# A change to a kernel

A Trainium2 kernel in Tile. Each change is traced through the code before it is run; then its result is given, and at the end why.

## The inputs

From the reference program:

~~~python
kernel_name = 'mk_xattn_seq_d4_seqx_r4_3fb1d8'
~~~

The reference program's inputs, by name, type and shape:

~~~text
x: float32 [16, 100, 512]
ctx_2048: float32 [16, 361, 512]
mask_Bx1xSxS2_ff0: float32 [16, 1, 100, 361]
mask_BxS2_bf1: bool [16, 361]
L0_xattn_Wq: float32 [512, 512]
L0_xattn_bq: float32 [512]
L0_xattn_Wk: float32 [512, 128]
L0_xattn_bk: float32 [128]
L0_xattn_Wv: float32 [512, 128]
L0_xattn_bv: float32 [128]
L0_xattn_Wo: float32 [512, 512]
L0_xattn_bo: float32 [512]
L0_xattn_gamma: float32 [512]
L0_xattn_beta: float32 [512]
L1_xattn_ln1_w: float32 [512]
L1_xattn_ln1_b: float32 [512]
L1_xattn_ln2_w: float32 [512]
L1_xattn_ln2_b: float32 [512]
L1_xattn_maa_x: float32 [512]
L1_xattn_maa_w1: float32 [512, 160]
L1_xattn_maa_w2: float32 [5, 32, 512]
L1_xattn_maa_stack: float32 [1, 5, 512]
L1_xattn_time_decay: float32 [512]
L1_xattn_td_w1: float32 [512, 64]
L1_xattn_td_w2: float32 [64, 512]
L1_xattn_u: float32 [32, 16, 1]
L1_xattn_Wr: float32 [512, 512]
L1_xattn_Wk: float32 [512, 512]
L1_xattn_Wv: float32 [512, 512]
L1_xattn_Wg: float32 [512, 512]
L1_xattn_Wo: float32 [512, 512]
L1_xattn_gn_w: float32 [512]
L1_xattn_gn_b: float32 [512]
L1_xattn_ffn_maa_k: float32 [512]
L1_xattn_ffn_maa_r: float32 [512]
L1_xattn_Wfk: float32 [512, 512]
L1_xattn_Wfr: float32 [512, 512]
L1_xattn_Wfv: float32 [512, 512]
L2_xattn_ln1_w: float32 [512]
L2_xattn_ln1_b: float32 [512]
L2_xattn_q_w: float32 [512, 512]
L2_xattn_q_b: float32 [512]
L2_xattn_k_w: float32 [512, 512]
L2_xattn_k_b: float32 [512]
L2_xattn_v_w: float32 [512, 512]
L2_xattn_v_b: float32 [512]
L2_xattn_cproj_w: float32 [512, 512]
L2_xattn_cproj_b: float32 [512]
L2_xattn_ln2_w: float32 [512]
L2_xattn_ln2_b: float32 [512]
L2_xattn_fc_w: float32 [512, 2048]
L2_xattn_fc_b: float32 [2048]
L2_xattn_proj_w: float32 [2048, 512]
L2_xattn_proj_b: float32 [512]
L3_xattn_ln1_w: float32 [512]
L3_xattn_ln1_b: float32 [512]
L3_xattn_ln2_w: float32 [512]
L3_xattn_ln2_b: float32 [512]
L3_xattn_maa_x: float32 [512]
L3_xattn_maa_w1: float32 [512, 160]
L3_xattn_maa_w2: float32 [5, 32, 512]
L3_xattn_maa_stack: float32 [1, 5, 512]
L3_xattn_time_decay: float32 [512]
L3_xattn_td_w1: float32 [512, 64]
L3_xattn_td_w2: float32 [64, 512]
L3_xattn_u: float32 [32, 16, 1]
L3_xattn_Wr: float32 [512, 512]
L3_xattn_Wk: float32 [512, 512]
L3_xattn_Wv: float32 [512, 512]
L3_xattn_Wg: float32 [512, 512]
L3_xattn_Wo: float32 [512, 512]
L3_xattn_gn_w: float32 [512]
L3_xattn_gn_b: float32 [512]
L3_xattn_ffn_maa_k: float32 [512]
L3_xattn_ffn_maa_r: float32 [512]
L3_xattn_Wfk: float32 [512, 512]
L3_xattn_Wfr: float32 [512, 512]
L3_xattn_Wfv: float32 [512, 512]
~~~

## The kernel

This version passes the check below. Parts that the changes do not touch are left out, as marked.

~~~python
from contextlib import ExitStack
from itertools import cycle
import concourse.bass as bass
import concourse.tile as tile
from concourse import mybir
from concourse.masks import make_identity
from concourse._compat import with_exitstack
F32 = mybir.dt.float32
U8 = mybir.dt.uint8
AF = mybir.ActivationFunctionType
ALU = mybir.AluOpType
AX = mybir.AxisListType
B, L, E, S2 = 16, 100, 512, 361
NC = E // 128
G = 4
NG = B // G
T = G * L
FLT_MAX = 3.4028234663852886e38
KW = 121
KEYS = ((0, 121), (240, 121), (121, 119))
BURST = (3, 2, 1, 0)
RWKV_VECS = [
    "ln1_w", "ln1_b", "ln2_w", "ln2_b", "maa_x", "stack0", "stack1", "stack2", "stack3", "stack4",
    "time_decay", "u", "gn_w", "gn_b", "ffn_maa_k", "ffn_maa_r",
]
L2_VECS = ["ln1_w", "ln1_b", "ln2_w", "ln2_b", "q_b", "k_b", "v_b"]
@with_exitstack
def xattn_sequence(ctx: ExitStack, tc: tile.TileContext, d: dict, out: bass.AP):
    nc = tc.nc
    PSUM = bass.MemoryType.PSUM
    const = ctx.enter_context(tc.tile_pool(name="const", bufs=1))
    xpool = ctx.enter_context(tc.tile_pool(name="xres", bufs=1))
    wring = ctx.enter_context(tc.tile_pool(name="wring", bufs=5))
    def psum_bank(es, name, bufs):
        pool = es.enter_context(tc.tile_pool(name=name, bufs=bufs, space=PSUM))
        return lambda n: pool.tile([128, 512], F32, tag="mm", name=n)
    def psum_ring(es, name, n):
        pool = es.enter_context(tc.tile_pool(name=name, bufs=1, space=PSUM))
        turns = cycle([pool.tile([128, 512], F32, name=f"{name}{i}") for i in range(n)])
        return lambda: next(turns)
    def load_w(src, name):
        t = wring.tile([128, NC, 512], F32, tag="w", name=name)
        nc.sync.dma_start(out=t, in_=src.rearrange("(c p) n -> p c n", p=128))
        return t
    def project(ps, lhs, rhs, n=NC):
        for c in range(n):
# ... lines 47 to 52 stand in the diff
        pin(nc.tensor.transpose(out, in_, ident))
    def project_pinned(ps, lhs, rhs, n=NC):
        for c in range(n):
            mm(out=ps, lhsT=lhs(c), rhs=rhs(c), start=(c == 0), stop=(c == n - 1))
    class Filler:
        def __init__(self):
            self.pieces, self.later, self.open, self.closed = [], [], None, None
        def add(self, us, slot, fn, then=None, delay=1, chain=None):
            self.pieces.append((us, slot, fn, then, delay, chain))
        def total(self):
            return sum(p[0] for p in self.pieces)
        def run(self, slot, us):
            self.slot = slot
            for item in [i for i in self.later if i[0] <= slot]:
                self.later.remove(item)
                item[1]()
            while us > 0:
                may = [p for p in self.pieces if p[1] <= slot and (p[5] in (None, self.open) or not self.open)]
                free = [p for p in may if not p[5] or p[5] is self.open or self.closed != slot]
                piece = next(iter(free + may), None)
                if piece is None:
                    return us
                self.take(piece)
                us -= piece[0]
            return us
        def take(self, piece):
            self.pieces.remove(piece)
            _, _, fn, then, delay, chain = piece
            fn()
            if chain:
                self.open = chain if any(p[5] == chain for p in self.pieces) else None
                self.closed = None if self.open else self.slot
            if then and delay:
                self.later.append((self.slot + delay, then))
            elif then:
                then()
        def close(self):
            while self.open:
                self.take(next(p for p in self.pieces if p[5] == self.open))
        def carry(self, slots):
            self.pieces = [(us, s - slots, *rest) for us, s, *rest in self.pieces]
            self.later = [(s - slots, fn) for s, fn in self.later]
            self.closed = None if self.closed is None else self.closed - slots
        def drain(self):
            while self.pieces or self.later:
                self.run(1 << 20, 1e9)
    ident = const.tile([128, 128], F32, name="ident")
    make_identity(nc, ident)
    mhalf = const.tile([128, G], F32, name="mhalf")
    nc.gpsimd.memset(mhalf, -0.5)
# ... lines 103 to 119 stand in the diff
        mv, rstd = ln_stats(pool, rows, eps, name)
        xn = []
        for i in range(G):
            t = pool.tile([L, E], F32, tag="xn", bufs=G + 1, name=f"xn_{name}_{i}")
            nc.vector.tensor_scalar(
                t, rows[i], mv[:, i, 0:1], rstd[:, i : i + 1], ALU.subtract, ALU.mult
            )
            xn.append(t)
        for c in range(NC):
            ps = bank(f"lnT_{name}_{c}")
            for i in range(G):
                nc.tensor.transpose(
                    ps[:, i * L : (i + 1) * L], xn[i][:, c * 128 : (c + 1) * 128], ident[:L, :L]
                )
            nc.scalar.activation(
                dst(c), ps[:, :T].rearrange("p (b t) -> p b t", t=L), AF.Identity,
                bias=bb[:, c : c + 1], scale=w[:, c : c + 1],
            )
    def layer0(next_weights):
        with ExitStack() as es:
            one = es.enter_context(tc.tile_pool(name="l0_one", bufs=1))
            two = es.enter_context(tc.tile_pool(name="l0_two", bufs=2))
            score = psum_ring(es, "l0_sc", 6)
            ps_acc = es.enter_context(tc.tile_pool(name="l0_acc", bufs=1, space=PSUM))
            ps_misc = es.enter_context(tc.tile_pool(name="l0_misc", bufs=1, space=PSUM))
            bank = lambda name: ps_misc.tile([128, 512], F32, tag="m", name=name)
            wk = one.tile([128, NC, 128], F32, name="l0_wk")
            wv = one.tile([128, NC, 128], F32, name="l0_wv")
            vec = one.tile([128, 6], F32, name="l0_vec")
            bq, bk, bv = vec[:, 0:4], vec[:, 4:5], vec[:, 5:6]
            rows = one.tile([L, 3, E], F32, name="l0_rows")
            par01 = one.tile([128, 2], F32, name="l0_par")
            bqs = one.tile([128, 4], F32, name="l0_bqs")
            kb = one.tile([128, 2], F32, name="l0_kb")
            i32 = ident.rearrange("p (r s) -> p s r", s=32)
            msel = one.tile([128, 2, KW], F32, name="l0_msel")
            osel = one.tile([KW, 8, 32], F32, name="l0_osel")
            rsel = one.tile([128, 4, 128], F32, name="l0_rsel")
            vzs = [one.tile([KW, 3, 2, 128], F32, name=f"vz{i}") for i in range(2)]
            nms = [one.tile([L, 4, 128], F32, name=f"nm{i}") for i in range(2)]
            live, qzs, xTs, last = {}, {}, {}, {}
            def load(b):
                ct = two.tile([128, NC, S2], F32, tag="ct", name=f"ct_{b}")
                nc.sync.dma_start(
                    out=ct,
                    in_=d["ctxT"][:, b * S2 : (b + 1) * S2].rearrange("(c p) s -> p c s", p=128),
                )
                mask = two.tile([L, S2], F32, tag="mask", bufs=3, name=f"mask_{b}")
                nc.sync.dma_start(out=mask, in_=d["mask0"][b])
                nc.sync.dma_start(out=xb[b], in_=d["x"][b])
                live[b] = {"ct": ct, "mask": mask}
            def load_x(g):
                xTs[g] = two.tile([128, NC, T], F32, tag="xT", bufs=1, name=f"xT_{g}")
                nc.sync.dma_start(
                    out=xTs[g],
                    in_=d["xT"][:, g * T : (g + 1) * T].rearrange("(c p) t -> p c t", p=128),
                )
            def chain(fill, us, slot, ps, lhs, rhs, then, n=NC, delay=1):
                bank_of = []
                key = object()
                def step(c):
                    if c == 0:
                        bank_of.append(ps())
                    mm(out=bank_of[0][1], lhsT=lhs(c), rhs=rhs(c), start=(c == 0), stop=(c == n - 1))
                for c in range(n):
                    last = c == n - 1
                    fill.add(
                        us, slot, lambda c=c: step(c), (lambda: then(bank_of[0][0])) if last else None, delay,
                        key,
                    )
            def queries(fill, g, q, slot=0):
                def ps():
                    if q == 0:
                        qzs[g] = two.tile([128, G, T], F32, tag="qz", name=f"qz_{g}")
# ... lines 194 to 200 stand in the diff
                    fill, 0.7, slot, ps, lambda c: wq[:, c, q * 128 : (q + 1) * 128],
                    lambda c: xTs[g][:, c, :], then, delay=0,
                )
            def keys(fill, b, slot=0):
                def ps():
                    live[b]["kz"] = two.tile([128, 2, S2], F32, tag="kz", bufs=3, name=f"kz_{b}")
                    t = bank(f"k_{b}")
# ... lines 208 to 214 stand in the diff
                chain(
                    fill, 0.63, slot, ps, lambda c: wk[:, c, :], lambda c: live[b]["ct"][:, c, :], then,
                    delay=0,
                )
            def values(fill, b, slot=0):
                vb = []
                key = object()
                def step(j):
                    if j == 0:
                        vb.append(bank(f"v_{b}"))
                    k0 = KEYS[j][0]
                    project_pinned(
                        vb[0][:KW, j * 128 : (j + 1) * 128],
                        lambda c: live[b]["ct"][:, c, k0 : k0 + KW], lambda c: wv[:, c, :],
                    )
                def then():
# ... lines 231 to 237 stand in the diff
                mt = []
                def step():
                    mt.append(bank(f"mT_{b}"))
                    for j, (k0, _) in enumerate(KEYS):
                        turn(mt[0][:KW, j * L : (j + 1) * L], live[b]["mask"][:, k0 : k0 + KW], ident[:L, :L])
# ... lines 243 to 249 stand in the diff
                mask, kz = live[b]["mask"], live[b]["kz"]
                nm, qz = nms[b % 2], qzs[b // G]
                sl = slice(b % G * L, (b % G + 1) * L)
                ss = [score() for r in range(4)]
                for r in BURST:
                    rs = slice(32 * r, 32 * r + 32)
                    mm(
                        out=ss[r][:L, :S2], lhsT=qz[rs, q, sl], rhs=kz[rs, par, :],
                        start=True, stop=True,
                    )
# ... lines 260 to 266 stand in the diff
            def turn_maxima(b):
                ps = bank(f"nmT_{b}")
# ... lines 269 to 277 stand in the diff
                sl = slice(b % G * L, (b % G + 1) * L)
                pt = t["pt"][k] = two.tile([KW, 4, T], F32, tag="pt", bufs=7, name=f"pt0_{b}_{k}")
                st = [score() for r in range(4)]
                for r in BURST:
                    rs = slice(32 * r, 32 * r + 32)
                    mm(
                        out=st[r][:KW, :T], lhsT=t["kz"][rs, par, k0 : k0 + KW],
                        rhs=qzs[b // G][rs, :, sl], start=True, stop=False,
                    )
                for r in range(4):
                    rs = slice(32 * r, 32 * r + 32)
                    mm(
                        out=st[r][:KW, :T], lhsT=msel[rs, par, :], rhs=t["nx"][rs, :],
# ... lines 291 to 309 stand in the diff
                def step():
                    if k == 0:
                        live[b]["acc"] = ps_acc.tile([128, 512], F32, tag="acc", name=f"acc_{b}")
                    for r in range(4):
                        rs = slice(32 * r, 32 * r + 32)
                        mm(
                            out=live[b]["acc"][rs, :T], lhsT=vzs[b % 2][:n, j, par, rs],
                            rhs=live[b]["pt"][k][:n, r, :], start=(k == 0), stop=(k == 5),
                        )
                fill.add(0.8, slot, step)
            def sums(fill, b, par, slot):
                def step(q):
                    for r in range(4):
                        rs = slice(32 * r, 32 * r + 32)
                        mm(
                            out=live[b]["acc"][rs, T : T + L], lhsT=osel[:, 4 * par + q, :],
                            rhs=live[b]["pa"][par][:, r, q * L : (q + 1) * L],
                            start=(par == 0 and q == 0), stop=(par == 1 and q == 3),
                        )
# ... lines 329 to 337 stand in the diff
                    )
            def divide(fill, b, slot):
                rb = []
                def step():
                    rb.append(bank(f"rb_{b}"))
                    for q in range(4):
                        mm(
                            out=rb[0][:, q * L : (q + 1) * L], lhsT=rsel[:, q, :], rhs=live[b]["rinv"],
                            start=True, stop=True,
# ... lines 347 to 353 stand in the diff
                def ps():
                    t = bank(f"o0_{b}")
# ... lines 356 to 371 stand in the diff
                    lambda q: wo[:, q, :], then,
                )
            nc.sync.dma_start(out=wk, in_=d["L0_Wk"].rearrange("(c p) n -> p c n", p=128))
            load(0)
            nc.sync.dma_start(out=vec, in_=d["L0_vec"])
            wq = load_w(d["L0_Wq"], "l0_wq")
            load_x(0)
            nc.sync.dma_start(out=wv, in_=d["L0_Wv"].rearrange("(c p) n -> p c n", p=128))
            load(1)
# ... lines 381 to 401 stand in the diff
                queries(fill, 0, q)
            fill.drain()
            turn_mask(fill, 0)
            values(fill, 0)
            keys(fill, 1)
            turn_mask(fill, 1)
            values(fill, 1)
            share = fill.total() / 7
            for x in range(8):
                maxima(0, x)
                fill.run(x, share)
# ... lines 413 to 419 stand in the diff
                g, bi = b // G, b % G
                if more2:
# ... lines 422 to 428 stand in the diff
                if more2:
                    keys(fill, b + 2)
                if prev:
                    sums(fill, b - 1, 1, 3)
                if more and prev:
                    values(fill, b + 1, 2)
                if more2:
                    turn_mask(fill, b + 2, 4)
                if prev:
                    divide(fill, b - 1, 5)
                attend(fill, b, 0, 6)
                if prev:
                    output(fill, b - 1, 8)
                for k in range(1, 5):
                    attend(fill, b, k, 2 * k + 5)
                if bi < 3 and g + 1 < NG:
                    for q in ((0, 1), (2,), (3,))[bi]:
                        queries(fill, g + 1, q, 4)
# ... lines 447 to 454 stand in the diff
                        fill.close()
                        turn_maxima(b)
                    due = fill.run(slot, due + share)
                fill.carry(len(ORDER))
                if b == 1:
                    next_weights()
            attend(fill, B - 1, 5, 0)
            sums(fill, B - 1, 0, 0)
            sums(fill, B - 1, 1, 0)
            divide(fill, B - 1, 1)
            output(fill, B - 1, 2)
            for slot in range(8):
                fill.run(slot, 100.0)
            fill.drain()
    def rwkv_vecs(pool, n):
        t = pool.tile([128, len(RWKV_VECS), NC], F32, tag="vec", name=f"vec_{n}")
        nc.sync.dma_start(out=t, in_=d[f"L{n}_vec"])
        return {k: t[:, i, :] for i, k in enumerate(RWKV_VECS)}
    def time_mix(n, ws, next_weights):
        with ExitStack() as es:
            one = es.enter_context(tc.tile_pool(name=f"l{n}a_one", bufs=1))
            two = es.enter_context(tc.tile_pool(name=f"l{n}a_two", bufs=2))
            dram = es.enter_context(
                tc.tile_pool(name=f"l{n}a_dram", bufs=2, space=bass.MemoryType.DRAM)
            )
            ps_vb = es.enter_context(tc.tile_pool(name=f"l{n}a_vb", bufs=2, space=PSUM))
            ps_acc = es.enter_context(tc.tile_pool(name=f"l{n}a_acc", bufs=1, space=PSUM))
            mm_tile = psum_bank(es, f"l{n}a_mm", 3)
            vec = rwkv_vecs(one, n)
            w1 = one.tile([128, NC, 160], F32, name="maa_w1")
            nc.sync.dma_start(out=w1, in_=d[f"L{n}_maa_w1"].rearrange("(c p) n -> p c n", p=128))
            w2a = one.tile([128, E], F32, name="maa_w2a")
            nc.sync.dma_start(out=w2a, in_=d[f"L{n}_maa_w2"][0:128, :])
            w2b = one.tile([32, E], F32, name="maa_w2b")
            nc.sync.dma_start(out=w2b, in_=d[f"L{n}_maa_w2"][128:160, :])
            td1 = one.tile([128, NC, 64], F32, name="td_w1")
            nc.sync.dma_start(out=td1, in_=d[f"L{n}_td_w1"].rearrange("(c p) n -> p c n", p=128))
            td2 = one.tile([64, E], F32, name="td_w2")
            nc.sync.dma_start(out=td2, in_=d[f"L{n}_td_w2"])
            st01 = one.tile([128, NC, B, 2], F32, name="st01")
            nc.sync.dma_start(out=st01, in_=d["st01"])
# ... lines 496 to 501 left out
            nc.vector.tensor_scalar(gwb[:, 0, :], vec["gn_w"], 0.5, None, ALU.mult)
            nc.vector.tensor_scalar(gwb[:, 1, :], vec["gn_b"], 0.5, None, ALU.mult)
            eps = one.tile([128, 1], F32, name="eps")
            nc.gpsimd.memset(eps, 1e-5)
            ones = one.tile([128, 128], F32, name="ones")
            nc.vector.tensor_copy(
                ones.rearrange("p (h i) -> p h i", i=16),
                heads8[:, :, None].to_broadcast([128, 8, 16]),
            )
            mean = one.tile([128, 128], F32, name="mean")
            nc.vector.tensor_scalar(mean, ones, 1.0 / 16, None, ALU.mult)
            fold = one.tile([128, 32], F32, name="fold")
            nc.vector.tensor_reduce(fold, ident.rearrange("p (r s) -> p s r", s=32), AX.X, ALU.add)
            sel = one.tile([128, 16, 32], F32, name="sel")
            for j in range(16):
                nc.vector.tensor_copy(
                    sel[:, j, :].rearrange("p (h i) -> p h i", i=16),
                    fold.rearrange("p (h j) -> p h j", j=16)[:, :, j : j + 1].to_broadcast([128, 2, 16]),
# ... lines 520 to 528 left out
            for r in range(4):
# ... lines 530 to 538 left out
                nc.scalar.copy(s0r[:, r].rearrange("p c g b -> p (c g b)"), ps[:, : NC * 64])
# ... lines 540 to 542 left out
            def projections(g):
# ... lines 544 to 552 left out
                rows = [xb[g * G + i] for i in range(G)]
                mv, rstd = ln_stats(two, rows, 1e-5, f"a{nm}")
                xn = []
                for i in range(G):
                    t = two.tile([L, E], F32, tag="xn", bufs=G, name=f"xn_a{nm}_{i}")
                    nc.vector.tensor_scalar(
                        t, rows[i], mv[:, i, 0:1], rstd[:, i : i + 1], ALU.subtract, ALU.mult
                    )
                    xn.append(t)
# ... lines 562 to 565 left out
                for c in range(NC):
# ... lines 567 to 578 left out
                    nc.vector.scalar_tensor_tensor(
                        steps(xm[:, c, :]), steps(sx[:, c, :]), vec["maa_x"][:, c : c + 1], xa(c),
                        ALU.mult, ALU.add,
# ... lines 582 to 591 left out
                def mixed(f, c):
# ... lines 593 to 602 left out
                    nc.vector.scalar_tensor_tensor(
                        tm, ps[:, :T], vec[f"stack{f}"][:, c : c + 1], sx[:, c, :], ALU.add, ALU.mult
                    )
                    nc.gpsimd.tensor_tensor(steps(xjs[f][:, c, :]), steps(tm), xa(c), ALU.add)
# ... lines 607 to 618 left out
                for co in range(NC):
                    nc.scalar.copy(k[:, co, :], linear(0, ws["Wk"], co, "k"))
# ... lines 621 to 635 left out
                for co in range(NC):
# ... lines 637 to 641 left out
                    nc.scalar.activation(
                        ew, ps[:, :T], AF.Exp, bias=vec["time_decay"][:, co : co + 1], scale=1.0
# ... lines 644 to 646 left out
                    nc.scalar.activation(steps(wd)[:, :, 1:L], steps(ew)[:, :, 0 : L - 1], AF.Exp, scale=-1.0)
                    store("w", co, wd)
                    yield 0.7
                for co in range(NC):
                    nc.scalar.copy(v[:, co, :], linear(2, ws["Wv"], co, "v"))
# ... lines 652 to 655 left out
                for co in range(NC):
                    r = stage(f"r_{nm}_{co}")
                    nc.scalar.copy(r, linear(3, ws["Wr"], co, "r"))
# ... lines 659 to 662 left out
                    nc.vector.scalar_tensor_tensor(
                        ruk, r, vec["u"][:, co : co + 1], k[:, co, :], ALU.mult, ALU.mult
# ... lines 665 to 669 left out
                    nc.vector.tensor_tensor(og, ps[:, :T], v[:, co, :], ALU.mult)
                    store("o", co, og)
                    yield 0.7
                for co in range(NC):
# ... lines 674 to 677 left out
                    nc.vector.scalar_tensor_tensor(g2, th, 1.0, ps, ALU.add, ALU.mult)
                    store("g", co, g2)
                    yield 2.8
            def recurrence(g, after):
# ... lines 682 to 685 left out
                def norm(c):
                    og = ogs[c]
                    nc.vector.tensor_tensor(og, accs[c][:, :T], og, ALU.add)
# ... lines 689 to 698 left out
                    nc.scalar.activation(sd, ps[:, :T], AF.Sqrt, bias=eps, scale=1.0)
                    nc.vector.reciprocal(sd, sd)
                    nc.gpsimd.tensor_tensor(og, og, sd, ALU.mult)
                    nc.vector.tensor_scalar(
                        og, og, gwb[:, 0, c : c + 1], gwb[:, 1, c : c + 1], ALU.mult, ALU.add
                    )
                    nc.gpsimd.tensor_tensor(g2[:, c, :], g2[:, c, :], og, ALU.mult)
                    yield
                def gather(c, rp, jg, a):
                    if (rp, jg) == (0, 0):
                        accs[c] = ps_acc.tile([128, 512], F32, tag="acc", name=f"out_{nm}_{c}")
# ... lines 710 to 715 left out
                    if (rp, jg) == (1, 3):
                        tails.append(norm(c))
                        next(tails[-1])
                for c in range(NC):
# ... lines 720 to 723 left out
                    for rp in range(2):
# ... lines 725 to 735 left out
                        for jg in range(4):
# ... lines 737 to 746 left out
                            nc.scalar.copy(
                                p4[:, :, :, 0], s0r[:, 2 * rp : 2 * rp + 2, c, jg, g * G : (g + 1) * G]
                            )
                            nc.vector.tensor_tensor(
                                p4[:, :, :, 1:L], p4[:, :, :, 1:L],
                                rep["k"].rearrange("p r (b t) -> p r b t", t=L)[:, :, :, 0 : L - 1], ALU.mult,
                            )
                            a = two.tile([128, 2, T], F32, tag="a", bufs=3, name=f"a_{nm}_{c}_{rp}_{jg}")
                            for i in range(2):
                                nc.vector.tensor_tensor_scan(
                                    a[:, i, :], rep["w"][:, i, :], pv[:, i, :T], 0.0, ALU.mult, ALU.add
                                )
                            nc.gpsimd.tensor_tensor(a, a, rep["r"], ALU.mult)
                            for t in tails:
                                next(t, None)
                            gathers.append((c, rp, jg, a))
# ... lines 763 to 765 left out
                def rest():
                    for item in gathers:
                        gather(*item)
# ... lines 769 to 772 left out
                    for i in range(G):
                        x = xb[g * G + i]
# ... lines 775 to 778 left out
                        nc.vector.tensor_tensor(x, ps[:L, :], x, ALU.add)
                        yield 3.4
                after.append(rest())
# ... lines 782 to 784 left out
            for g in range(NG):
# ... lines 786 to 789 left out
                for _ in recurrence(g, waiting):
                    due += 3.3
                    while due > 0:
                        us = next(fill, None)
                        if us is None:
# ... lines 795 to 801 left out
    def channel_mix(n, ws, next_weights, last):
        with ExitStack() as es:
            one = es.enter_context(tc.tile_pool(name=f"l{n}b_one", bufs=1))
# ... lines 805 to 810 left out
            for g in range(NG):
# ... lines 812 to 819 left out
                for c in range(NC):
# ... lines 821 to 823 left out
                    for t, m in ((xk, "ffn_maa_k"), (xr, "ffn_maa_r")):
                        nc.vector.scalar_tensor_tensor(
                            t[:, c, :].rearrange("p (b t) -> p b t", t=L), sx, vec[m][:, c : c + 1], xc,
                            ALU.mult, ALU.add,
                        )
                kk = two.tile([128, NC, T], F32, tag="kk", name=f"kk_{nm}")
                for co in range(NC):
# ... lines 831 to 837 left out
                    nc.gpsimd.tensor_tensor(kk[:, co, :], rl, rl, ALU.mult)
                for i in range(G):
# ... lines 840 to 847 left out
                    nc.vector.scalar_tensor_tensor(th, th, 1.0, ps[:L, :], ALU.add, ALU.mult)
                    nc.vector.scalar_tensor_tensor(xb[b], th, 0.5, xb[b], ALU.mult, ALU.add)
                    if last:
                        nc.sync.dma_start(out=out[b], in_=xb[b])
# ... lines 852 to 856 left out
    def layer2_attention(ws, next_weights):
        with ExitStack() as es:
            one = es.enter_context(tc.tile_pool(name="l2a_one", bufs=1))
            two = es.enter_context(tc.tile_pool(name="l2a_two", bufs=2))
            score = psum_ring(es, "l2a_sc", 4)
            ps_acc = es.enter_context(tc.tile_pool(name="l2a_acc", bufs=1, space=PSUM))
# ... lines 863 to 866 left out
            row = one.tile([L, E], F32, name="l2_cb")
            nc.sync.dma_start(out=row, in_=d["L2_cproj_b"].partition_broadcast(L))
# ... lines 869 to 871 left out
            m8T = one.tile([KW, 3, B], F32, name="m8T")
            scale = 1.0 / 32.0 ** 0.5
            ones = one.tile([128, KW], F32, name="l2_ones")
            nc.gpsimd.memset(ones, 1.0)
            nms = []
            for i in range(2):
                nm = one.tile([L, NC, 128], F32, name=f"nm2_{i}")
                nc.gpsimd.memset(nm, 0.0)
                nms.append(nm)
            live, yTs, qTs = {}, {}, {}
            def load(b):
                ct = two.tile([128, NC, S2], F32, tag="ct", name=f"ct2_{b}")
# ... lines 884 to 889 left out
                live[b] = {"ct": ct, "m8": m8}
            def normed(g):
                rows = [xb[g * G + i] for i in range(G)]
                mv, rstd = ln_stats(two, rows, 1e-5, f"l2a_{g}")
                xn = []
                for i in range(G):
                    t = two.tile([L, E], F32, tag="xn", bufs=G, name=f"xn_l2a_{g}_{i}")
                    nc.vector.tensor_scalar(
                        t, rows[i], mv[:, i, 0:1], rstd[:, i : i + 1], ALU.subtract, ALU.mult
                    )
                    xn.append(t)
# ... lines 901 to 912 left out
            def queries(g, co):
# ... lines 914 to 920 left out
                nc.vector.tensor_scalar(
                    qTs[g][:, co, :], ps[:, :T], vec["q_b"][:, co : co + 1], scale, ALU.add, ALU.mult
                )
            def masks(b):
                t = live[b]
                m8 = t["m8"]
                some = t["some"] = two.tile([128, 2], F32, tag="some", name=f"some_{b}")
                nc.vector.tensor_reduce(some[:, 0:1], m8, AX.X, ALU.max)
                nc.vector.tensor_scalar(some[:, 1:2], some[:, 0:1], FLT_MAX, None, ALU.mult)
                t["mask"] = two.tile([L, S2], F32, tag="mask", name=f"mask2_{b}")
                nc.vector.tensor_scalar(
                    t["mask"], m8[:L], 1.0, some[:L, 1:2], ALU.subtract, ALU.mult
                )
                t["kmask"] = two.tile([KW, 3], F32, tag="kmask", bufs=3, name=f"kmask_{b}")
                nc.vector.tensor_scalar(
                    t["kmask"], m8T[:, :, b], 1.0, some[:KW, 1:2], ALU.subtract, ALU.mult
                )
                t["kbias"] = two.tile([128, NC], F32, tag="kbias", name=f"kbias_{b}")
                nc.vector.tensor_scalar(t["kbias"], vec["k_b"], some[:, 0:1], None, ALU.mult)
                t["kT"] = two.tile([128, NC, S2], F32, tag="kT", bufs=3, name=f"kT2_{b}")
                t["vt"] = two.tile([KW, 3, E], F32, tag="vt", name=f"v2_{b}")
                t["pt"] = []
            def keys(b, co):
                t = live[b]
# ... lines 945 to 953 left out
            def values(b, j):
                k0 = KEYS[j][0]
                ps = bank(f"v2_{b}_{j}")
                project_pinned(
                    ps[:KW, :], lambda c: live[b]["ct"][:, c, k0 : k0 + KW],
                    lambda c: ws["v_w"][:, c, :],
                )
                nc.scalar.copy(live[b]["vt"][:, j, :], ps[:KW, :])
            def maxima(b, c):
                t, qT = live[b], qTs[b // G]
# ... lines 964 to 971 left out
                for r in range(4):
                    junk = two.tile([L, S2], F32, tag="junk", bufs=1, name=f"junk2_{b}_{c}_{r}")
                    col = 32 * r + c
                    nc.vector.tensor_tensor_reduce(
                        out=junk, in0=ss[r][:L, :S2], in1=t["mask"], scale=-1.0, scalar=FLT_MAX,
                        op0=ALU.add, op1=ALU.min, accum_out=nms[b % 2][:, c, col : col + 1],
                    )
            def turn_maxima(b):
# ... lines 980 to 982 left out
                live[b]["nx"] = two.tile([128, T], F32, tag="nx", bufs=1, name=f"nx_{b}")
                nc.scalar.copy(live[b]["nx"], ps[:, :T])
            def weights(b, j):
                t, qT = live[b], qTs[b // G]
                k0 = KEYS[j][0]
                sl = slice(b % G * L, (b % G + 1) * L)
                st = [score() for r in range(4)]
                for r in BURST:
                    rs = slice(32 * r, 32 * r + 32)
                    mm(out=st[r][:KW, :T], lhsT=ones[rs, :], rhs=t["nx"][rs, :], start=True, stop=False)
                for c in range(NC):
                    for r in range(4):
                        rs = slice(32 * r, 32 * r + 32)
                        mm(
                            out=st[r][:KW, c * L : (c + 1) * L], lhsT=t["kT"][rs, c, k0 : k0 + KW],
                            rhs=qT[rs, c, sl], start=False, stop=(c == NC - 1),
                        )
                pt = two.tile([KW, 4, T], F32, tag="pt", bufs=4, name=f"pt2_{b}_{j}")
                t["pt"].append(pt)
                for r in range(4):
                    nc.scalar.activation(
                        pt[:, r, :], st[r][:KW, :T], AF.Exp, bias=t["kmask"][:, j : j + 1], scale=1.0
                    )
                if j == 1:
                    t["pa"] = two.tile([KW, 4, T], F32, tag="pa", bufs=1, name=f"pa2_{b}")
                    nc.gpsimd.tensor_tensor(t["pa"], t["pt"][0], pt, ALU.add)
                elif j == 2:
                    n = KEYS[2][1]
                    nc.gpsimd.tensor_tensor(t["pa"][:n], t["pa"][:n], pt[:n], ALU.add)
            def attend(b):
                t = live[b]
                acc = t["acc"] = ps_acc.tile([128, 512], F32, tag="acc", name=f"av2_{b}")
                for c in range(NC):
                    for j, (_, n) in enumerate(KEYS):
                        for r in range(4):
                            h0 = 32 * r
                            mm(
                                out=acc[h0 : h0 + 32, c * L : (c + 1) * L],
                                lhsT=t["vt"][:n, j, c * 128 + h0 : c * 128 + h0 + 32],
                                rhs=t["pt"][j][:n, r, c * L : (c + 1) * L],
                                start=(j == 0), stop=(j == 2),
                            )
            def divide(b):
                t = live[b]
                sm = misc(f"sum2_{b}")
                for r in range(4):
                    mm(
                        out=sm[32 * r : 32 * r + 32, :T], lhsT=ones[:KW, :32], rhs=t["pa"][:, r, :],
# ... lines 1031 to 1033 left out
                nc.vector.reciprocal(y, sm[:, :T])
                nc.vector.tensor_tensor(y, t["acc"][:, :T], y, ALU.mult)
            def output(b):
                y = live[b]["y"]
# ... lines 1038 to 1041 left out
                nc.vector.tensor_tensor(xb[b], ps[:L, :], xb[b], ALU.add)
                del live[b]
# ... lines 1044 to 1047 left out
            for j, (k0, _) in enumerate(KEYS):
                turn(ps[:KW, j * B : (j + 1) * B], mfr[:, k0 : k0 + KW], ident[:B, :B])
            nc.vector.tensor_copy(m8T.rearrange("p j b -> p (j b)"), ps[:KW, : 3 * B])
# ... lines 1051 to 1065 left out
            project_pinned(
                ps[:L, :], lambda c: vec["v_b"][:, c : c + 1].to_broadcast([128, L]),
                lambda c: ws["cproj_w"][:, c, :],
            )
            nc.vector.tensor_tensor(row, ps[:L, :], row, ALU.add)
            for b in range(B):
# ... lines 1072 to 1077 left out
                nc.gpsimd.tensor_tensor(xb[b], xb[b], row, ALU.add)
# ... lines 1079 to 1081 left out
                weights(b, 0)
# ... lines 1083 to 1090 left out
                weights(b, 1)
# ... lines 1092 to 1099 left out
                weights(b, 2)
# ... lines 1101 to 1118 left out
    def layer2_ffn(fc, next_weights):
        with ExitStack() as es:
            one = es.enter_context(tc.tile_pool(name="l2b_one", bufs=1))
# ... lines 1122 to 1132 left out
            row = one.tile([L, E], F32, name="l2_pb")
            nc.sync.dma_start(out=row, in_=d["L2_proj_b"].partition_broadcast(L))
            for g in range(NG):
# ... lines 1136 to 1150 left out
                for i in range(G):
                    x = xb[g * G + i]
                    nc.gpsimd.tensor_tensor(x, x, row, ALU.add)
# ... lines 1154 to 1157 left out
                    nc.vector.tensor_tensor(x, ps[:L, :], x, ALU.add)
# ... lines 1159 to 1172 left out
def kernel(**inputs):
# ... lines 1174 to 1194 left out
    bq = get(p + "bq").reshape(8, 4, 16).transpose(0, 2, 1).reshape(128, 4)
    a["L0_vec"] = np.concatenate([bq, chunks(get(p + "bk")), chunks(get(p + "bv"))], axis=1)
# ... lines 1197 to 1228 left out
~~~

## The check

Each version is built for the chip and then run in the instruction-level simulator with its race detector on. The run must end, and the outputs must be finite and agree with the reference within bounds. A version can fail by a data race, a semaphore race, a deadlock, NaN or inf, wrong values, a read of memory that it has not written, or a refusal by the build. The simulator fills memory that was never written with NaN and refuses most reads of bytes that still belong to an earlier tile. Tile gives a tile its slot at its first write; tiles of one tag take their slots in the order in which the code first writes them, while other ready work may be reordered; a deadlock over slots is found when the kernel is built.

## Change 1, to the kernel above

~~~diff
--- before.py
+++ after.py
@@ -47,6 +47,13 @@
             nc.tensor.matmul(out=ps, lhsT=lhs(c), rhs=rhs(c), start=(c == 0), stop=(c == n - 1))
     def pin(ins):
         tc.keep_in_program_order(ins)
+    class InOrder:
+        def __init__(self, engine):
+            self.engine = engine
+        def __getattr__(self, name):
+            op = getattr(self.engine, name)
+            return lambda *args, **kw: tc.keep_in_program_order(op(*args, **kw))
+    vector, scalar, gpsimd = InOrder(nc.vector), InOrder(nc.scalar), InOrder(nc.gpsimd)
     def mm(**kw):
         pin(nc.tensor.matmul(**kw))
     def turn(out, in_, ident):
@@ -103,17 +110,17 @@
     heads8 = const.tile([128, 8], F32, name="heads8")
     nc.vector.tensor_reduce(heads8, ident.rearrange("p (h j) -> p h j", j=16), AX.X, ALU.add)
     xb = [xpool.tile([L, E], F32, tag=f"x{b}", name=f"x{b}") for b in range(B)]
-    def ln_stats(pool, rows, eps, name):
+    def ln_stats(pool, rows, eps, name, vector=nc.vector, gpsimd=nc.gpsimd):
         n = len(rows)
         mv = pool.tile([L, n, 2], F32, tag="mv", name=f"mv_{name}")
         rstd = pool.tile([L, n], F32, tag="rstd", name=f"rstd_{name}")
         ve = pool.tile([L, n], F32, tag="ve", name=f"ve_{name}")
         for i, row in enumerate(rows):
             st = pool.tile([L, 6], F32, tag="st", name=f"st_{name}_{i}")
-            nc.vector.bn_stats(out=st, in_=row)
-            nc.vector.bn_aggr(out=mv[:, i, :], in_=st)
-        nc.gpsimd.tensor_scalar(ve, mv[:, :, 1], eps, None, ALU.add)
-        nc.gpsimd.tensor_tensor(rstd, ve, mhalf[:L, :n], ALU.pow)
+            vector.bn_stats(out=st, in_=row)
+            vector.bn_aggr(out=mv[:, i, :], in_=st)
+        gpsimd.tensor_scalar(ve, mv[:, :, 1], eps, None, ALU.add)
+        gpsimd.tensor_tensor(rstd, ve, mhalf[:L, :n], ALU.pow)
         return mv, rstd
     def ln_to_channels(pool, g, w, bb, dst, eps, name, bank):
         rows = [xb[g * G + i] for i in range(G)]
@@ -194,7 +201,7 @@
                     t = bank(f"q_{g}_{q}")
                     return t, t[:, :T]
                 def then(t):
-                    nc.scalar.activation(
+                    scalar.activation(
                         qzs[g][:, q, :], t[:, :T], AF.Identity, bias=bqs[:, q : q + 1], scale=0.25
                     )
                 chain(
@@ -208,7 +215,7 @@
                     return t, t[:, :S2]
                 def then(t):
                     for par in range(2):
-                        nc.scalar.activation(
+                        scalar.activation(
                             live[b]["kz"][:, par, :], t[:, :S2], AF.Identity,
                             bias=kb[:, par : par + 1], scale=par01[:, par : par + 1],
                         )
@@ -231,7 +238,7 @@
                     v = vb[0][:KW, : 3 * 128].rearrange("p (j r h s) -> p h j r s", j=3, h=2, s=16)
                     for par in range(2):
                         z = vzs[b % 2][:, :, par, :].rearrange("p j (r h s) -> p h j r s", h=2, s=16)
-                        nc.scalar.copy(z[:, par], v[:, par])
+                        scalar.copy(z[:, par], v[:, par])
                 for j in range(3):
                     fill.add(0.9, slot, lambda j=j: step(j), then if j == 2 else None, 0, key)
             def turn_mask(fill, b, slot=0):
@@ -243,7 +250,7 @@
                 def then():
                     t = live[b]
                     t["maskT"] = two.tile([KW, 3, L], F32, tag="maskT", bufs=3, name=f"maskT_{b}")
-                    nc.scalar.copy(t["maskT"].rearrange("p j t -> p (j t)"), mt[0][:KW, : 3 * L])
+                    scalar.copy(t["maskT"].rearrange("p j t -> p (j t)"), mt[0][:KW, : 3 * L])
                 fill.add(0.5, slot, step, then, 0, object())
             def maxima(b, x):
                 par, q = x // 4, x % 4
@@ -260,7 +267,7 @@
                 for r in range(4):
                     junk = two.tile([L, S2], F32, tag="junk", bufs=1, name=f"junk_{b}_{par}_{q}_{r}")
                     col = 32 * r + par
-                    nc.vector.tensor_tensor_reduce(
+                    vector.tensor_tensor_reduce(
                         out=junk, in0=ss[r][:L, :S2], in1=mask, scale=-1.0, scalar=FLT_MAX,
                         op0=ALU.add, op1=ALU.min, accum_out=nm[:, q, col : col + 1],
                     )
@@ -269,9 +276,9 @@
                 for q in BURST:
                     turn(ps[:, q * L : (q + 1) * L], nms[b % 2][:, q, :], ident[:L, :L])
                 live[b]["nx"] = two.tile([128, T], F32, tag="nx", bufs=1, name=f"nx0_{b}")
-                nc.scalar.copy(live[b]["nx"], ps[:, :T])
+                scalar.copy(live[b]["nx"], ps[:, :T])
                 live[b]["pt"], live[b]["pa"] = {}, {}
-            def weights(b, k):
+            def weights(fill, b, k):
                 par, j = k // 3, k % 3
                 t = live[b]
                 k0 = KEYS[j][0]
@@ -291,19 +298,21 @@
                         start=False, stop=True,
                     )
                 for r in range(4):
-                    nc.vector.tensor_tensor(
+                    vector.tensor_tensor(
                         pt[:, r, :].rearrange("p (q t) -> p q t", t=L),
                         st[r][:KW, :T].rearrange("p (q t) -> p q t", t=L),
                         t["maskT"][:, j, None, :].to_broadcast([KW, 4, L]), ALU.add,
                     )
-                nc.scalar.activation(pt, pt, AF.Exp)
-                if j == 1:
-                    pa = t["pa"][par] = two.tile([KW, 4, T], F32, tag="pa", name=f"pa_{b}_{par}")
-                    nc.gpsimd.tensor_tensor(pa, t["pt"][k - 1], pt, ALU.add)
-                elif j == 2:
-                    n = KEYS[2][1]
-                    pa = t["pa"][par]
-                    nc.gpsimd.tensor_tensor(pa[:n], pa[:n], pt[:n], ALU.add)
+                def exp():
+                    scalar.activation(pt, pt, AF.Exp)
+                    if j == 1:
+                        pa = t["pa"][par] = two.tile([KW, 4, T], F32, tag="pa", name=f"pa_{b}_{par}")
+                        gpsimd.tensor_tensor(pa, t["pt"][k - 1], pt, ALU.add)
+                    elif j == 2:
+                        n = KEYS[2][1]
+                        pa = t["pa"][par]
+                        gpsimd.tensor_tensor(pa[:n], pa[:n], pt[:n], ALU.add)
+                fill.later.append((fill.slot + 1, exp))
             def attend(fill, b, k, slot):
                 par, j = k // 3, k % 3
                 n = KEYS[j][1]
@@ -329,9 +338,9 @@
                 def then():
                     t = live[b]
                     t["rinv"] = two.tile([128, L], F32, tag="rinv", name=f"rinv_{b}")
-                    nc.vector.reciprocal(t["rinv"], t["acc"][:, T : T + L])
+                    vector.reciprocal(t["rinv"], t["acc"][:, T : T + L])
                     t["y"] = two.tile([128, T], F32, tag="y", bufs=1, name=f"y0_{b}")
-                    nc.scalar.copy(t["y"], t["acc"][:, :T])
+                    scalar.copy(t["y"], t["acc"][:, :T])
                 for q in range(4):
                     fill.add(
                         0.25, slot, lambda q=q: step(q), then if par == 1 and q == 3 else None, 0
@@ -347,7 +356,7 @@
                         )
                 def then():
                     y = live[b]["y"]
-                    nc.vector.tensor_tensor(y, rb[0][:, :T], y, ALU.mult)
+                    vector.tensor_tensor(y, rb[0][:, :T], y, ALU.mult)
                 fill.add(1.0, slot, step, then, 1, object())
             def output(fill, b, slot):
                 st = {}
@@ -356,16 +365,16 @@
                     return t, t[:L, :]
                 def then(t):
                     v = two.tile([L, E], F32, tag="v", bufs=1, name=f"res0_{b}")
-                    nc.vector.tensor_tensor(v, t[:L, :], xb[b], ALU.add)
-                    st["v"], (st["mv"], st["rstd"]) = v, ln_stats(two, [v], 1e-6, f"0_{b}")
+                    vector.tensor_tensor(v, t[:L, :], xb[b], ALU.add)
+                    st["v"], (st["mv"], st["rstd"]) = v, ln_stats(two, [v], 1e-6, f"0_{b}", vector, gpsimd)
                     fill.later.append((fill.slot + 5, scaled))
                 def scaled():
                     v, mv, rstd = st["v"], st["mv"], st["rstd"]
-                    nc.vector.tensor_scalar(
+                    vector.tensor_scalar(
                         v, v, mv[:, 0, 0:1], rstd[:, 0:1], ALU.subtract, ALU.mult
                     )
-                    nc.gpsimd.tensor_tensor(v, v, rows[:, 1, :], ALU.mult)
-                    nc.gpsimd.tensor_tensor(xb[b], v, rows[:, 2, :], ALU.add)
+                    gpsimd.tensor_tensor(v, v, rows[:, 1, :], ALU.mult)
+                    gpsimd.tensor_tensor(xb[b], v, rows[:, 2, :], ALU.add)
                     del live[b]
                 chain(
                     fill, 0.88, slot, ps, lambda q: live[b]["y"][:, q * L : (q + 1) * L],
@@ -381,21 +390,21 @@
             wo = load_w(d["L0_Wo"], "l0_wo")
             nc.sync.dma_start(out=rows, in_=d["L0_rows"].partition_broadcast(L))
             h8 = heads8.rearrange("p (r two) -> p two r", two=2)
-            nc.vector.tensor_reduce(par01, h8, AX.X, ALU.add)
-            nc.vector.tensor_scalar(bqs, bq, 0.25, None, ALU.mult)
-            nc.vector.tensor_scalar(kb, par01, bk, None, ALU.mult)
+            vector.tensor_reduce(par01, h8, AX.X, ALU.add)
+            vector.tensor_scalar(bqs, bq, 0.25, None, ALU.mult)
+            vector.tensor_scalar(kb, par01, bk, None, ALU.mult)
             m2 = one.tile([128, 2], F32, name="l0_m2")
-            nc.vector.tensor_reduce(m2, i32[:, 0:2, :], AX.X, ALU.add)
-            nc.vector.tensor_copy(msel, m2[:, :, None].to_broadcast([128, 2, KW]))
+            vector.tensor_reduce(m2, i32[:, 0:2, :], AX.X, ALU.add)
+            vector.tensor_copy(msel, m2[:, :, None].to_broadcast([128, 2, KW]))
             for t in nms + vzs + [osel]:
-                nc.gpsimd.memset(t, 0.0)
+                gpsimd.memset(t, 0.0)
             for i in range(8):
-                nc.gpsimd.memset(osel[:, i, i : i + 1], 1.0)
-                nc.vector.tensor_copy(
+                gpsimd.memset(osel[:, i, i : i + 1], 1.0)
+                vector.tensor_copy(
                     rsel[:, i % 4, :].rearrange("p (r h c) -> p h r c", h=2, c=16)[:, i // 4],
                     i32[:, i, :, None].to_broadcast([128, 4, 16]),
                 )
-            nc.gpsimd.memset(osel[:, 0, 8:32], 1.0)
+            gpsimd.memset(osel[:, 0, 8:32], 1.0)
             fill = Filler()
             keys(fill, 0)
             for q in range(4):
@@ -413,7 +422,7 @@
             fill.drain()
             ps = bank("l0_bv")
             project_pinned(ps[:L, :], lambda q: bv.to_broadcast([128, L]), lambda q: wo[:, q, :])
-            nc.vector.tensor_tensor(rows[:, 0, :], ps[:L, :], rows[:, 0, :], ALU.add)
+            vector.tensor_tensor(rows[:, 0, :], ps[:L, :], rows[:, 0, :], ALU.add)
             ORDER = ["S0", "S1", "T0", "S2", "T1", "S3", "T2", "S4", "T3", "S5", "T4", "S6", "T5", "S7"]
             for b in range(B):
                 more, more2, prev = b + 1 < B, b + 2 < B, b > 0
@@ -422,7 +431,7 @@
                     load(b + 2)
                 if bi == 0 and g + 1 < NG:
                     load_x(g + 1)
-                nc.gpsimd.tensor_tensor(xb[b], xb[b], rows[:, 0, :], ALU.add)
+                gpsimd.tensor_tensor(xb[b], xb[b], rows[:, 0, :], ALU.add)
                 if prev:
                     attend(fill, b - 1, 5, 1)
                     sums(fill, b - 1, 0, 1)
@@ -447,8 +456,9 @@
                 share = fill.total() / len(ORDER)
                 due = 0.0
                 for slot, (kind, i) in enumerate(ORDER):
+                    fill.slot = slot
                     if kind == "T":
-                        weights(b, int(i))
+                        weights(fill, b, int(i))
                     elif more:
                         maxima(b + 1, int(i))
                     if slot == 0:
~~~

### Trace

1. The diff, in order.
 - `InOrder` wraps an engine so that each instruction passes through `tc.keep_in_program_order`; `vector`, `scalar` and `gpsimd` are the wrapped engines.
 - `ln_stats` takes engines as arguments: tags mv, rstd, ve, st.
 - `queries`, `keys`, `values`, `turn_mask`: their bank evacuations go to pinned `scalar`. The bank is tag "m" of `l0_misc`, bufs=1.
 - `maxima`, `turn_maxima`: pinned reduces (junk, nm) and a pinned nx copy.
 - `weights`: pinned mask adds. The Exp and the pa adds move into `exp()`, queued for `fill.slot + 1`.
 - `sums`, `divide`, `output`: pinned vector, scalar and gpsimd work on rinv, y, v, xb.
 - Setup operations are pinned.
 - The main loop sets `fill.slot = slot` and passes `fill` to `weights`.

2. Does a deferred Exp run before the matmul that reads pt? T_k stands at index 2k+2 of ORDER, so `exp` is queued for 2k+3, and `run` empties `later` before taking pieces. `attend` of k=0 is at slot 6, of k=1..4 at 2k+5, of k=5 in the next batch at slot 1. T5 is at 12, its Exp at 13, which is still inside the batch. `sums` reads pa only in the next batch. Each reader is traced after its writer, so this closes.

3. Are names and operands sound? `fill.slot` is set before `weights`. `par`, `j`, `k`, `t` and `pt` in `exp` are locals of one call, so no late binding arises. gpsimd touches only SBUF tiles (pa, v, xb, ve), so the rule of the Trainium skill's PSUM page that GpSimd cannot touch PSUM is kept.

4. Do the pt buffers suffice? Tag pt has 7 buffers, so T5 of batch b needs attend(b-1,4) finished. That piece has slot 13 of batch b-1, and the share spends the whole total by slot 13, so it precedes. This closes.

5. Can pinning close a cycle through the single "m" bank? `divide` adds its piece with delay 1: `fill.add(1.0, slot, step, then, 1, object())`. Its matmuls write rb; the only reader, `vector.tensor_tensor(y, rb[0][:, :T], y, ALU.mult)`, is traced in the next slot's `run`, which comes after that slot's `weights` or `maxima`. If another chain takes the bank in the slot where divide ran, its first matmul must wait for that reader. `take` sets `closed` to the slot, but the choice is `next(iter(free + may), None)`: with no free piece, a chain is still taken. So the piece schedule has to be run.

6. First, b=3 (bi=3, no queries). The total is attend5 0.8, sums 1.0, keys 2.52, sums 1.0, values 2.7, mask 0.5, divide 1.0, attend0 0.8, output 3.52, attends 3.2 = 17.04; share 1.217. Remainders: slot 0, two keys, -0.043; slot 1, attend5 and two sums, -0.126; slot 2, two sums and a key, -0.039; slot 3, last key and three sums, -0.202; slot 4, a sum and a value, -0.135; slot 5, two values, -0.718; slot 6, the mask, -0.001; slot 7, divide leaves 0.216, and attend0, which has no chain, is free and takes it. Output ends in slot 10 at -0.453. No chain follows a delayed one, so this batch closes. All pieces are spent by slot 13.

7. Now b=4 (bi=0, g=1). Two query chains are added at slot 4: 8 pieces of 0.7. The total is 22.64; share 1.617.
 - Slot 0: three keys, 1.617 - 1.89 = -0.273.
 - Slot 1: 1.344; attend5 and three sums, -0.206.
 - Slot 2: 1.411; the fourth sum 1.161, the last key 0.531 (delay 0), then no free piece, so a value: -0.369.
 - Slot 3: 1.249; four sums 0.249, a value -0.651.
 - Slot 4: 0.966; the last value 0.066, then the mask -0.434. Both evacuate with delay 0.
 - Slot 5: 1.183; divide leaves 0.183, `closed` = 5, its `then` queued for 6. attend0 has slot 6, so `free` is empty. `may` holds the query chain, and its first piece is taken.

 That piece calls `bank(f"q_{g}_{q}")` and issues a pinned matmul into the one bank still held by rb.

8. What stands before the reader of rb? Slot 6 is "T2": `weights(fill, b, 2)` is traced before `fill.run(6, ...)`. Its score matmuls go through `mm`, pinned on TensorE behind the query matmul. Its four `vector.tensor_tensor` mask adds read those scores and are pinned on VectorE ahead of divide's multiply. The chain is then:
 - the query matmul waits for rb's slot, that is for divide's multiply;
 - divide's multiply stands behind T2's mask adds;
 - the mask adds wait for T2's matmuls;
 - T2's matmuls stand behind the query matmul.

 This is a cycle. Before the change the multiply used unpinned `nc.vector` and could be placed ahead of the mask adds, so the same piece order was harmless.

9. Could the deferred Exp or the new `fill.slot` break the cycle? At slot 5, `run` sets the same slot itself, and the Exp of T1 was run at the start of that `run`. Neither moves divide's `then` earlier. The Trainium skill's PSUM page states that the VectorE queue is strict FIFO, so once emitted in this order the multiply cannot pass the adds.

10. Remaining places: junk (bufs=1) is used by VectorE alone; nx is rewritten at slot 0 after all readers of the previous batch are traced. Neither adds a cycle.

11. Weighing: no race or unwritten read appeared. The cycle of steps 7 and 8 follows from the piece costs and the pinned order, on every schedule, and the build's slot allocation meets it before any value is computed. The forecast is a deadlock over the "m" bank in layer 0, at b=4 if not sooner.

Verdict before the run: it deadlocks (chance of passing: 7 in 100).

### Result

The version deadlocked.

~~~text
DeadlockException: Deadlock detected!
Tile l1_Wg_5326 (needed by I-5327, InstDMACopy from kernel.py::43) is waiting for a slot of tag 'w' of pool 'wring' (bufs=5); all of that tag's slots are held by l0_wo_141, l0_wq_131, l1_Wk_922, l1_Wr_926, l1_Wv_924.
Tile xT_3_2844 (needed by I-2845, InstDMACopy from kernel.py::180) is waiting for a slot of tag 'xT' of pool 'l0_two' (bufs=1); all of that tag's slots are held by xT_2_1565.
Tile mask_8_2209 (needed by I-2210, InstDMACopy from kernel.py::175) is waiting for a slot of tag 'mask' of pool 'l0_two' (bufs=3); all of that tag's slots are held by mask_5_1249, mask_6_1562, mask_7_1890.
Tile ct_8_2207 (needed by I-2208, InstDMACopy from kernel.py::170) is waiting for a slot of tag 'ct' of pool 'l0_two' (bufs=2); all of that tag's slots are held by ct_6_1560, ct_7_1888.
Tile q_2_0_1731 (needed by I-1732, InstMatmult from kernel.py::58) is waiting for a slot of tag 'm' of pool 'l0_misc' (bufs=1); all of that tag's slots are held by rb_3_1725.
If the tiles on a line above must be live at the same time, raise bufs= for their tag or give some of them another tag.
  line 1235, in kernel: with tile.TileContext(nc) as tc:
~~~

## Trying a fix

Steps 7 and 8 found it: the message's `q_2_0_1731`, needed by I-1732, waits for tag 'm' (bufs=1), held by `rb_3_1725`. Each bank reader must be traced before another chain starts; `output` inherits the same `delay=1`, so both readers move to their last matmul.

~~~diff
--- before.py
+++ after.py
@@ -358,5 +358,5 @@
                     y = live[b]["y"]
                     vector.tensor_tensor(y, rb[0][:, :T], y, ALU.mult)
-                fill.add(1.0, slot, step, then, 1, object())
+                fill.add(1.0, slot, step, then, 0, object())
             def output(fill, b, slot):
                 st = {}
@@ -379,5 +379,5 @@
                 chain(
                     fill, 0.88, slot, ps, lambda q: live[b]["y"][:, q * L : (q + 1) * L],
-                    lambda q: wo[:, q, :], then,
+                    lambda q: wo[:, q, :], then, delay=0,
                 )
             nc.sync.dma_start(out=wk, in_=d["L0_Wk"].rearrange("(c p) n -> p c n", p=128))
~~~

With delay 0, `take` traces the reader of rb or o0 before any later query, so the bank waits only on earlier instructions. `scaled` moves one slot earlier. For b=15, output(14) ends in slot 9 and `scaled` runs in slot 0 of the final loop, before output(15) rewrites `v` (bufs=1) in slot 2. No tile or space is added; a fault hidden behind the first stop remains the main risk. Chance of passing: 88 in 100.

The patched version passed the check.

The check passes, so with `delay=0` the cycle is gone and no second fault shows. The patched version was not run on a chip. The patch cures the fault and gives up the one-slot deferral of both readers. "must be traced before another chain starts" is too strong: it is enough that the reader does not itself wait for that chain. The hunk in `output` was not tested alone. The default `delay=1` in `chain` can bring the hazard back for a new caller.

## Why change 1 failed

The deciding rule is in the code: with one slot and `tc.keep_in_program_order`, the reader that frees the bank must not itself wait for the slot's next writer, so it may not be traced behind work pinned on its own engine that depends on that writer. T2's mask adds are such work for divide's multiply. The same piece selection stood in the passing kernel; there the multiply was on unpinned `nc.vector` and could be scheduled before the mask adds. That the adds are the link is likely: the message names only the slot.

On a chip. The build stops while the instructions are being ordered, so no program exists and nothing reaches a chip.

The trace in hindsight. Steps 7 and 8 decided it, and the message bears them out. Recounted, 17.04, 22.64, both shares and every slot remainder hold to rounding. The -0.001 of slot 6 in step 6 is zero before the share is rounded, so its sign is not established; on either sign that batch closes, with divide in slot 7. A remainder above zero would let slot 6 take attend0, because the mask's chain has just closed there and divide is not free; otherwise attend0 runs in slot 7. One statement is false, in step 6: "No chain follows a delayed one". Output, a chain, follows the delayed divide, from slot 8; that batch still closes because `run` in slot 8 traces the multiply that reads rb before it takes output's first piece. Step 9 cites the VectorE FIFO, but the build-time order comes from `keep_in_program_order`. The result settles "b=4 if not sooner": the stuck pair belongs to b=4. The patched version passes with both readers moved, and no second fault appeared.

To carry over. When engine instructions become pinned to program order, simulate the piece scheduler with its real costs, and check for each single-slot bank that its deferred reader does not wait, through its inputs, through a slot it needs for its own output or through pinned work ahead of it on its own engine, for the bank's next writer.
